# A change to a kernel

A Trainium2 kernel in raw Bass for eight cores. Each change is traced through the code before it is run; then its result is given, and at the end why.

## The inputs

From the reference program:

~~~python
kernel_name = 'mk_seq_postln_d1_jaxref_1024_c2f0b5'
def setup_inputs(seed: int = 0):
    np.random.seed(seed)
    _w = jnp.asarray
    def _L0_attn_setup():
        import jax, jax.numpy as jnp
        import numpy as np
        import math
        D = 1024
        key = jax.random.key(seed)
        ks = jax.random.split(key, 5)
        B, S = (4, 2048)
        scale = 1.0 / math.sqrt(D)
        x = jax.random.normal(ks[0], (B, S, D), dtype=jnp.float32)
        W_qkv = jax.random.normal(ks[1], (D, 3 * D), dtype=jnp.float32) * scale
        b_qkv = jax.random.normal(ks[2], (3 * D,), dtype=jnp.float32) * 0.01
        W_out = jax.random.normal(ks[3], (D, D), dtype=jnp.float32) * scale
        b_out = jax.random.normal(ks[4], (D,), dtype=jnp.float32) * 0.01
        return {'x': x, 'W_qkv': W_qkv, 'b_qkv': b_qkv, 'W_out': W_out, 'b_out': b_out}
    _L0_attn_in = _L0_attn_setup()
    def _L0_ffn_setup():
        import jax, jax.numpy as jnp
        import numpy as np
        DM, NE, ES, ESZ = (1024, 16, 4, 64)
        BATCH, SEQ = (8, 2048)
        key = jax.random.key(seed)
        k = jax.random.split(key, 5)
        scale = 0.02
        return {'x': jax.random.normal(k[0], (BATCH, SEQ, DM), dtype=jnp.float32), 'controller': jax.random.normal(k[1], (DM, NE, ES), dtype=jnp.float32) * scale, 'f1': jax.random.normal(k[2], (DM, NE, ES, ESZ), dtype=jnp.float32) * scale, 'f2': jax.random.normal(k[3], (NE, ES, ESZ, DM), dtype=jnp.float32) * scale, 'bias': jax.random.normal(k[4], (NE, ES, ESZ), dtype=jnp.float32) * scale}
    _L0_ffn_in = _L0_ffn_setup()
    _d = {
        "L0_attn_x": _L0_attn_in["x"],
        "L0_attn_W_qkv": _L0_attn_in["W_qkv"],
        "L0_attn_b_qkv": _L0_attn_in["b_qkv"],
        "L0_attn_W_out": _L0_attn_in["W_out"],
        "L0_attn_b_out": _L0_attn_in["b_out"],
        "L0_ffn_controller": _L0_ffn_in["controller"],
        "L0_ffn_f1": _L0_ffn_in["f1"],
        "L0_ffn_f2": _L0_ffn_in["f2"],
        "L0_ffn_bias": _L0_ffn_in["bias"],
    }
    _x0 = _d["L0_attn_x"]
    _d["L0_attn_x"] = jax.random.normal(jax.random.fold_in(jax.random.key(seed), 1), (8, 4096, 1024), dtype=_x0.dtype)
    del _x0
    return _d
~~~

## The kernel

This version passes the check below.

~~~python
import numpy as np
import ml_dtypes
from contextlib import ExitStack
import concourse.bass as bass
import concourse.mybir as mybir
from concourse.bass_utils import run_bass_kernel_spmd
F32 = mybir.dt.float32
BF16 = mybir.dt.bfloat16
AF = mybir.ActivationFunctionType
ALU = mybir.AluOpType
AX = mybir.AxisListType
S = 4096
D = 1024
NC = 8
ES = 64
FW = 64
G = S // 16
NT = S // 128
NH = 2 * NT
SCALE = 1.0 / 32.0
class Line:
    def __init__(self, sem):
        self.sem = sem
        self.n = 0
        self.ops = []
        self.passed = {}
    def wait(self, *tokens):
        for t in tokens:
            if t is not None and t[1] > self.passed.get(t[0], 0):
                self.passed[t[0]] = t[1]
                self.ops.append(("wait", t[0], t[1]))
    def do(self, fn):
        self.ops.append(("do", fn, None))
    def mark(self, fn):
        self.n += 1
        self.ops.append(("mark", fn, self.sem))
        return (self.sem, self.n)
def build_nc():
    nc = bass.Bass("TRN2", target_bir_lowering=False)
    def din(name, shape, dt=F32):
        return nc.dram_tensor(name, shape, dt, kind="ExternalInput").ap()
    x_d = din("x", [S, D])
    xt_d = din("xt", [D, S])
    wqt_d = din("wqt", [D, D])
    wkt_d = din("wkt", [D, D])
    wvt_d = din("wvt", [D, D])
    wo_d = din("wo", [D, D])
    bcol_d = din("bcol", [128, 24])
    bout_d = din("bout_t", [128, D])
    ctrl_d = din("ctrl", [128, NC * 128])
    f1_d = din("f1", [32 * 128, 1024])
    f2_d = din("f2", [ES * FW, D])
    fbias_d = din("fbias_t", [128, 32])
    tie_d = din("tie", [128, 136])
    glmask_d = din("glmask", [128, 8])
    ident_d = din("ident", [128, 128], BF16)
    y_d = nc.dram_tensor("y", [S, D], F32, kind="ExternalOutput").ap()
    hsp_d = nc.dram_tensor("hsp", [S, D], BF16, kind="Internal").ap()
    f1b_d = nc.dram_tensor("f1b", [32 * 128, 1024], BF16, kind="Internal").ap()
    f2b_d = nc.dram_tensor("f2b", [ES * FW, D], BF16, kind="Internal").ap()
    stack = ExitStack()
    def sb(name, shape, dt):
        return stack.enter_context(nc.sbuf_tensor(name, shape, dt))
    A = sb("arenaA", [128, 32768], BF16)
    B = sb("xT", [128, 32768], BF16)
    V = sb("vw", [128, 32768], BF16)
    WC = sb("wcrow", [128, 1024], F32)
    PC = sb("permC", [128, S], BF16)
    CB = sb("ctrlb", [128, NC * 128], BF16)
    IDT = sb("identb", [128, 128], BF16)
    FBT = sb("fbias", [128, 32], F32)
    GLM = sb("glm", [128, 8], F32)
    BC = sb("bcols", [128, 24], F32)
    BCB = sb("bcolsb", [128, 24], BF16)
    UB = sb("ubias", [128, 8], F32)
    SM = sb("small", [128, 64], F32)
    BN = sb("bnbuf", [128, 160], F32)
    PS = stack.enter_context(nc.psum_tensor("ps", [128, 4096], F32))
    def bank(i):
        return PS[:, i * 512:(i + 1) * 512]
    WV, WO, W2, AM = 0, 8192, 16384, 24576
    QP, P, PT, XR, HB, HT, RT = 0, 4096, 6144, 10240, 16384, 18432, 20480
    XRF = A[:, XR:XR + 6144].bitcast(F32)
    LGF = A[:, RT:RT + 544].bitcast(F32)
    LG = LGF[:, 0:128]
    TIE = LGF[:, 128:256]
    PEN = LGF[:, 256:264]
    GMX = LGF[:, 264:272]
    SCR = A[:, RT + 544:RT + 1568]
    PTM = A[:, 22528:24576]
    WQ, WK, STG = 0, 8192, 16384
    STF = V[:, STG:STG + 16384].bitcast(F32)
    CO = PC[:, 0:2048].bitcast(F32)
    BO = PC[:, 2048:4096].bitcast(F32)
    EPS = SM[:, 0:1]
    T, VE, C, GP, SP = Line("sT"), Line("sV"), Line("sC"), Line("sG"), Line("sS")
    chans = {}
    def dma(q, chan, dst, src, **kw):
        chans[chan] = chans.get(chan, 0) + 16
        q.ops.append(("dma", lambda e, d=dst, s=src, k=kw: e.dma_start(d, s, **k), chan))
        return (chan, chans[chan])
    def mm(out, lhsT, rhs, first, last, mark=False, **kw):
        fn = lambda e, o=out, l=lhsT, r=rhs, a=first, z=last, k=kw: e.matmul(o, l, r, start=a, stop=z, **k)
        if mark:
            return T.mark(fn)
        T.do(fn)
    def tpose(out, src, ident):
        return T.mark(lambda e, o=out, s=src, i=ident: e.transpose(o, s, i))
    def act(out, src, func, **kw):
        return C.mark(lambda e, o=out, s=src, f=func, k=kw: e.activation(o, s, f, **k))
    def ve(method, *a, **kw):
        return VE.mark(lambda e, m=method, a=a, k=kw: m(e, *a, **k))
    copy = lambda e, *a, **k: e.tensor_copy(*a, **k)
    tt = lambda e, *a, **k: e.tensor_tensor(*a, **k)
    ts = lambda e, *a, **k: e.tensor_scalar(*a, **k)
    stt = lambda e, *a, **k: e.scalar_tensor_tensor(*a, **k)
    rmax = lambda e, *a, **k: e.reduce_max(*a, **k)
    recip = lambda e, *a, **k: e.reciprocal(*a, **k)
    bns = lambda e, *a, **k: e.bn_stats(*a, **k)
    bna = lambda e, *a, **k: e.bn_aggr(*a, **k)
    mset = lambda e, *a, **k: e.memset(*a, **k)
    d_bc = dma(C, "bc", BC[:], bcol_d)
    t_eps = ve(mset, EPS, 1e-5)
    C.wait(t_eps)
    act(SM[:, 1:2], EPS, AF.Identity)
    VE.wait(d_bc)
    t_bcb = ve(copy, BCB[:], BC[:])
    def rows(src, d, col, width, dst):
        return (src[d * 128:(d + 1) * 128, col:col + width], dst)
    def halves(src, k, half, at, arena):
        return (src[k * 256:(k + 1) * 256, half * 512:half * 512 + 512].rearrange("(t p) c -> p t c", p=128),
                arena[:, at + k * 2048:at + (k + 1) * 2048].rearrange("p (t c) -> p t c", t=2)[:, :, half * 512:half * 512 + 512])
    feeds = []
    for right, left, r_at, l_at, arena in ((wkt_d, wqt_d, WK, WQ, V), (wo_d, wvt_d, WO, WV, A)):
        for k in range(4):
            for d in (2 * k, 2 * k + 1):
                feeds.append(rows(right, d, 0, 1024, arena[:, r_at + d * 1024:r_at + (d + 1) * 1024]))
            feeds.append(halves(left, k, 0, l_at, arena))
        for k in range(4):
            feeds.append(halves(left, k, 1, l_at, arena))
    for b in range(4):
        for c in range(NC):
            feeds.append(rows(xt_d, c, b * 1024, 1024, B[:, c * S + b * 1024:c * S + (b + 1) * 1024]))
    fed = [None] * len(feeds)
    def feed(j):
        src, dst = feeds[j]
        slot = STF[:, (j % 8) * 1024:(j % 8 + 1) * 1024]
        if len(dst.shape) == 3:
            slot = slot.rearrange("p (t c) -> p t c", t=2)
        if j >= 8:
            SP.wait(fed[j - 8])
        landed = dma(SP, "st%d" % (j % 8), slot, src)
        if j % 2 == 0:
            VE.wait(landed)
            fed[j] = ve(copy, dst, slot)
        else:
            C.wait(landed)
            fed[j] = act(dst, slot, AF.Identity)
    bank_free = [None] * 8
    def product(dst, left, right, first_feed, part):
        for d in range(NC):
            T.wait(fed[first_feed + d // 2 * 3 + d % 2], fed[first_feed + (12 + d // 2 if part else d // 2 * 3 + 2)])
            for r in range(4):
                for h in range(2):
                    bk = r * 2 + h
                    if d == 0:
                        T.wait(bank_free[bk])
                    row = part * 4 + r
                    done = mm(bank(bk), left(d)[:, row * 128:(row + 1) * 128],
                              right(d)[:, h * 512:(h + 1) * 512], d == 0, d == NC - 1, mark=True)
                    if d == NC - 1:
                        out = A[:, dst + row * 1024 + h * 512:dst + row * 1024 + (h + 1) * 512]
                        yield bk, done, out
    def evacuate(triples):
        toks = []
        for n, (bk, done, out) in enumerate(triples):
            if n % 2 == 0:
                VE.wait(done)
                bank_free[bk] = ve(copy, out, bank(bk))
            else:
                C.wait(done)
                bank_free[bk] = act(out, bank(bk), AF.Identity)
            toks.append(bank_free[bk])
        return toks
    wk = lambda d: V[:, WK + d * 1024:WK + (d + 1) * 1024]
    wq = lambda d: V[:, WQ + d * 1024:WQ + (d + 1) * 1024]
    wv = lambda d: A[:, WV + d * 1024:WV + (d + 1) * 1024]
    wo = lambda d: A[:, WO + d * 1024:WO + (d + 1) * 1024]
    def feed_to(n):
        while fed_n[0] < n:
            feed(fed_n[0])
            fed_n[0] += 1
    fed_n = [0]
    feed_to(13)
    am_done = evacuate(list(product(AM, wq, wk, 0, 0)))
    feed_to(22)
    GP.wait(fed[16])
    d_bo = dma(GP, "bo", BO, bout_d)
    d_cb = dma(GP, "cb", CB[:], ctrl_d)
    d_id = dma(GP, "id", IDT[:], ident_d)
    d_fb = dma(GP, "fb", FBT[:], fbias_d)
    d_gl = dma(GP, "gl", GLM[:], glmask_d)
    am_done += evacuate(list(product(AM, wq, wk, 0, 1)))
    feed_to(26)
    T.wait(t_bcb, bank_free[0], bank_free[1], bank_free[2])
    for m in range(NC):
        for d in range(NC):
            t_u = mm(bank(0)[:, m:m + 1], wk(d)[:, m * 128:(m + 1) * 128], BCB[:, d:d + 1],
                     d == 0, d == NC - 1, mark=(d == NC - 1))
    for h in range(2):
        for d in range(NC):
            t_wc = mm(bank(1 + h), BCB[:, 8 + d:9 + d].broadcast_to([128, 128]),
                      wq(d)[:, h * 512:(h + 1) * 512], d == 0, d == NC - 1, mark=(d == NC - 1))
    VE.wait(t_u)
    t_ub = ve(copy, UB[:], bank(0)[:, 0:8])
    VE.wait(t_wc)
    t_wcs = ve(copy, WC[:], PS[:, 512:3 * 512])
    bank_free[0], bank_free[1], bank_free[2] = t_ub, t_wcs, t_wcs
    feed_to(28)
    w2_done = evacuate(list(product(W2, wv, wo, 16, 0)))
    feed_to(34)
    w2_done += evacuate(list(product(W2, wv, wo, 16, 1)))
    feed_to(40)
    T.wait(bank_free[0], bank_free[1])
    for h in range(2):
        for d in range(NC):
            t_co = mm(bank(h), BCB[:, 16 + d:17 + d].broadcast_to([128, 128]),
                      wo(d)[:, h * 512:(h + 1) * 512], d == 0, d == NC - 1, mark=(d == NC - 1))
    VE.wait(t_co, d_bo)
    t_co2 = ve(tt, CO, PS[:, 0:1024], BO, ALU.add)
    bank_free[0], bank_free[1] = t_co2, t_co2
    T.wait(*w2_done)
    for t in range(NT):
        if t % 8 == 0:
            b = t // 8
            T.wait(*[fed[32 + b * 8 + c] for c in range(NC)])
        if t < 12:
            feed_to(40 + 2 * (t + 1))
        if t == 16:
            VE.wait(*fed)
        for h in range(2):
            bk = (t * 2 + h) % 8
            T.wait(bank_free[bk])
            for c in range(NC):
                done = mm(bank(bk), B[:, c * S + t * 128:c * S + (t + 1) * 128],
                          A[:, W2 + c * 1024 + h * 512:W2 + c * 1024 + (h + 1) * 512],
                          c == 0, c == NC - 1, mark=(c == NC - 1))
            VE.wait(done, t_wc)
            bank_free[bk] = ve(tt, V[:, t * 1024 + h * 512:t * 1024 + (h + 1) * 512],
                               bank(bk), CO[:, h * 512:(h + 1) * 512], ALU.add)
    v_done = t_co_used = bank_free[7]
    v_T = done
    cast_tok = [None, None]
    casts = [0]
    def cast_piece(n):
        if n < 32:
            cast_tok[0] = dma(GP, "fc1", f1b_d[n * 128:(n + 1) * 128, :], f1_d[n * 128:(n + 1) * 128, :])
        else:
            m = n - 32
            cast_tok[1] = dma(GP, "fc2", f2b_d[m * 128:(m + 1) * 128, :], f2_d[m * 128:(m + 1) * 128, :])
    XV = lambda i: XRF[:, (i % 3) * 1024:(i % 3 + 1) * 1024]
    HV = lambda i: A[:, HB + (i % 2) * 1024:HB + (i % 2 + 1) * 1024]
    HTV = lambda i: A[:, HT + (i % 2) * 1024:HT + (i % 2 + 1) * 1024]
    def sm(i, k, n=1):
        o = 4 + (i % 2) * 28 + k
        return SM[:, o:o + n]
    x_land = [None] * NT
    xr_free = [None] * NT
    c_tok = [None] * NT
    mx_tok = {}
    nb_tok = {}
    ex_tok = {}
    pt_tok = {}
    ct_tok = {}
    fac_tok = [None] * NT
    w_tok = [None] * NT
    m1_tok = [None] * NT
    m2_tok = [None] * NT
    agg_tok = [None] * NT
    rs_tok = [None] * NT
    h_tok = [None] * NT
    ht_tok = [None] * NT
    hst_tok = [None] * NT
    lgm_tok = [None] * NT
    lg_tok = [None] * NT
    prm_tok = [None] * NT
    ptr_tok = [None] * NT
    ptm_tok = [None] * NT
    d_tie = [None]
    def load_x(i):
        if i < NT:
            SP.wait(xr_free[i - 3] if i >= 3 else v_T)
            x_land[i] = dma(SP, "xr%d" % (i % 3), XV(i), x_d[i * 128:(i + 1) * 128, :])
    q_done = [None]
    def q_block(b):
        for m in range(NC):
            bk = m % 4
            T.wait(bank_free[bk])
            for c in range(NC):
                done = mm(bank(bk), A[:, AM + c * 1024 + m * 128:AM + c * 1024 + (m + 1) * 128],
                          B[:, c * S + b * 512:c * S + (b + 1) * 512], c == 0, c == NC - 1, mark=(c == NC - 1))
            q_done[0] = done
            C.wait(done)
            bank_free[bk] = act(A[:, QP + m * 512:QP + (m + 1) * 512], bank(bk), AF.Identity, bias=UB[:, m:m + 1])
        return bank_free[3]
    def scores(n):
        i, h = n // 2, n % 2
        for kb in range(4):
            T.wait(bank_free[kb])
            for c in range(NC):
                done = mm(bank(kb), A[:, QP + c * 512 + (i % 4) * 128:QP + c * 512 + (i % 4 + 1) * 128],
                          B[:, c * S + h * 2048 + kb * 512:c * S + h * 2048 + (kb + 1) * 512],
                          c == 0, c == NC - 1, mark=(c == NC - 1))
            mx_tok[n, kb] = done
    def maximum(n, kb):
        VE.wait(mx_tok[n, kb])
        mx_tok[n, kb] = ve(rmax, sm(n // 2, kb), bank(kb), AX.X)
    def row_const(i):
        VE.wait(x_land[i], t_wcs, c_tok[i - 1] if i >= 1 else None)
        c_tok[i] = ve(stt, SCR, XV(i), 1.0, WC[:], ALU.mult, ALU.mult, accum_out=sm(i, 5))
    def half_bias(n):
        i, h = n // 2, n % 2
        VE.wait(mx_tok[n, 3], ex_tok.get((n - 1, 1)))
        t = ve(rmax, sm(i, 4), sm(i, 0, 4), AX.X)
        VE.wait(t)
        t = ve(tt, sm(i, 6 + h), sm(i, 4), sm(i, 5), ALU.add)
        VE.wait(t)
        nb_tok[n] = ve(ts, sm(i, 8), sm(i, 6 + h), sm(i, 5), -SCALE, ALU.subtract, ALU.mult)
    def exponent(n):
        i, h = n // 2, n % 2
        C.wait(nb_tok[n])
        for p in range(2):
            C.wait(pt_tok.get((n - 1, p)))
            ex_tok[n, p] = act(A[:, P + p * 1024:P + (p + 1) * 1024], PS[:, p * 1024:(p + 1) * 1024], AF.Exp,
                               bias=sm(i, 8), scale=SCALE, accum_out=sm(i, 10 + 2 * h + p))
            bank_free[2 * p] = bank_free[2 * p + 1] = ex_tok[n, p]
    def turn(n):
        for p in range(2):
            SP.wait(ex_tok[n, p], ct_tok.get(n - 2))
            dst = A[:, PT + (n % 2) * 2048 + p * 1024:PT + (n % 2) * 2048 + (p + 1) * 1024].rearrange(
                "p (c r) -> p c r", c=8)
            pt_tok[n, p] = dma(SP, "pt%d" % ((n % 2) * 2 + p), dst, A[:, P + p * 1024:P + (p + 1) * 1024],
                               transpose=True)
    def context(n):
        i, h = n // 2, n % 2
        for kt in range(16):
            if kt % 8 == 0:
                T.wait(pt_tok[n, kt // 8])
            for v in range(2):
                bk = 4 + 2 * h + v
                if kt == 0:
                    T.wait(bank_free[bk])
                done = mm(bank(bk), A[:, PT + (n % 2) * 2048 + kt * 128:PT + (n % 2) * 2048 + (kt + 1) * 128],
                          V[:, (h * 16 + kt) * 1024 + v * 512:(h * 16 + kt) * 1024 + (v + 1) * 512],
                          kt == 0, kt == 15, mark=(kt == 15))
        ct_tok[n] = done
    def weights_of(i):
        VE.wait(nb_tok[2 * i], nb_tok[2 * i + 1])
        t = ve(tt, sm(i, 14), sm(i, 6), sm(i, 7), ALU.max)
        VE.wait(t)
        t = ve(ts, sm(i, 15), sm(i, 14), -SCALE, None, ALU.mult)
        C.wait(t)
        t = act(sm(i, 16, 2), sm(i, 6, 2), AF.Exp, bias=sm(i, 15), scale=SCALE)
        VE.wait(t, ex_tok[2 * i + 1, 1])
        t = ve(tt, sm(i, 18, 2), sm(i, 10, 4).rearrange("p (h t) -> p h t", t=2)[:, :, 0],
               sm(i, 10, 4).rearrange("p (h t) -> p h t", t=2)[:, :, 1], ALU.add)
        VE.wait(t)
        t = ve(tt, sm(i, 18, 2), sm(i, 18, 2), sm(i, 16, 2), ALU.mult)
        VE.wait(t)
        t = ve(tt, sm(i, 20), sm(i, 18), sm(i, 19), ALU.add)
        VE.wait(t)
        t = ve(recip, sm(i, 21), sm(i, 20))
        VE.wait(t)
        w_tok[i] = ve(ts, sm(i, 22, 2), sm(i, 16, 2), sm(i, 21), None, ALU.mult)
    def merge1(i):
        VE.wait(ct_tok[2 * i], w_tok[i], x_land[i])
        m1_tok[i] = ve(stt, XV(i), PS[:, 4 * 512:6 * 512], sm(i, 22), XV(i), ALU.mult, ALU.add)
        bank_free[4] = bank_free[5] = m1_tok[i]
    def merge2(i):
        VE.wait(ct_tok[2 * i + 1], m1_tok[i])
        m2_tok[i] = ve(stt, XV(i), PS[:, 6 * 512:8 * 512], sm(i, 23), XV(i), ALU.mult, ALU.add)
        bank_free[6] = bank_free[7] = m2_tok[i]
    def stats(i):
        VE.wait(m2_tok[i])
        o = (i % 2) * 16
        ve(bns, BN[:, o:o + 6], XV(i)[:, 0:512])
        t = ve(bns, BN[:, o + 6:o + 12], XV(i)[:, 512:1024])
        VE.wait(t)
        agg_tok[i] = ve(bna, BN[:, o + 12:o + 14], BN[:, o:o + 12])
    def rstd(i):
        o = (i % 2) * 16
        C.wait(agg_tok[i], t_eps)
        t = act(BN[:, o + 14:o + 15], BN[:, o + 13:o + 14], AF.Ln, bias=EPS)
        C.wait(t)
        rs_tok[i] = act(BN[:, o + 14:o + 15], BN[:, o + 14:o + 15], AF.Exp, scale=-0.5)
    def normal(i):
        o = (i % 2) * 16
        VE.wait(rs_tok[i], hst_tok[i - 2] if i >= 2 else None, ht_tok[i - 2] if i >= 2 else None)
        h_tok[i] = ve(ts, HV(i), XV(i), BN[:, o + 12:o + 13], BN[:, o + 14:o + 15], ALU.subtract, ALU.mult)
        xr_free[i] = h_tok[i]
    def store_h(i):
        GP.wait(h_tok[i])
        hst_tok[i] = dma(GP, "h%d" % (i % 2), hsp_d[i * 128:(i + 1) * 128, :], HV(i))
        SP.wait(h_tok[i], lgm_tok[i - 2] if i >= 2 else None)
        ht_tok[i] = dma(SP, "ht%d" % (i % 2), HTV(i).rearrange("p (c r) -> p c r", c=8), HV(i), transpose=True)
    def chosen_bank(i):
        return (3, 3) if i == NT - 1 else (6, 4)
    def logits(i):
        bk = chosen_bank(i)[0]
        T.wait(ht_tok[i], bank_free[bk], d_cb)
        for c in range(NC):
            done = mm(bank(bk)[:, 0:128], CB[:, c * 128:(c + 1) * 128], HTV(i)[:, c * 128:(c + 1) * 128],
                      c == 0, c == NC - 1, mark=(c == NC - 1))
        lgm_tok[i] = done
    def choose(i):
        bk = chosen_bank(i)[0]
        VE.wait(lgm_tok[i], d_tie[0])
        t = ve(tt, LG, bank(bk)[:, 0:128], TIE, ALU.add)
        bank_free[bk] = t
        VE.wait(t)
        l3 = LG.rearrange("p (g t) -> p g t", t=16)
        t = ve(rmax, GMX, l3, AX.X)
        VE.wait(t)
        t = ve(tt, GMX, GMX, PEN, ALU.add)
        VE.wait(t, t_co_used)
        prm_tok[i] = ve(tt, PC[:, i * 128:(i + 1) * 128].rearrange("p (g t) -> p g t", t=16), l3,
                        GMX.unsqueeze(2).broadcast_to([128, 8, 16]), ALU.is_equal)
    def turn_perm(i):
        bk = chosen_bank(i)[1]
        T.wait(prm_tok[i], bank_free[bk], d_id)
        ptr_tok[i] = tpose(bank(bk)[:, 0:64].bitcast(BF16), PC[:, i * 128:(i + 1) * 128], IDT[:])
    def keep_perm(i):
        VE.wait(ptr_tok[i])
        bk = chosen_bank(i)[1]
        v = bank(bk)[:, 0:64].bitcast(BF16).rearrange("p (q g e) -> p q e g", q=2, g=2)
        ptm_tok[i] = ve(rmax, PTM[:, i * 64:(i + 1) * 64].rearrange("p (q e) -> p q e", q=2), v, AX.X)
        bank_free[bk] = ptm_tok[i]
    SEL, INN, PB, F1S = 0, 8192, (24576, 16384), 28672
    INP, YS = (0, 16384), 24576
    YF = A[:, YS:YS + 8192].bitcast(F32)
    ST, MV, RS, SH = 32, 128, 144, 152
    hl_tok = {}
    pb_tok = {}
    g_tok = {}
    sel_tok = {}
    f1_ld = [None] * 32
    f1_tok = {}
    f2_ld = []
    in_tok = {}
    s_tok = {}
    inp_tok = {}
    sw_tok = [None] * 16
    co_tok = [None] * 64
    hr_ld = [None] * 64
    st_tok = [None] * 64
    ag_tok = [None] * NT
    ln2_tok = [None] * 8
    sh_tok = [None] * 8
    po_tok = [None] * 64
    y_dma = [None] * 64
    am_free = [None]
    def load_h(k, lo, hi, half):
        SP.wait(mx_tok[NH - 1, 3], pt_tok[NH - 1, 0], pt_tok[NH - 1, 1], *[hst_tok[t] for t in range(lo, hi)])
        cols = slice(half * 512, half * 512 + 512)
        tok = dma(SP, "hl%d" % (k + 10 * half),
                  B[:, lo * 1024:hi * 1024].rearrange("p (t d) -> p t d", d=1024)[:, :, cols],
                  hsp_d[lo * 128:hi * 128, :].rearrange("(t p) d -> p t d", p=128)[:, :, cols])
        for t in range(lo, hi):
            hl_tok[t, half] = tok
    h_parts = [(g, 4 * g, 4 * g + 4) for g in range(7)] + [(7, 28, 30), (8, 30, 31), (9, 31, 32)]
    def choices(ec, b):
        GP.wait(*[ptm_tok[t] for t in range(b * 8, b * 8 + 8)])
        GP.wait(d_gl, am_free[0])
        if ec == 1:
            GP.wait(hst_tok[NT - 1], hst_tok[NT - 2], ht_tok[NT - 1], ht_tok[NT - 2], lgm_tok[NT - 1])
        if ec >= 2:
            GP.wait(g_tok[(ec - 2) * 8 + 7, 2 * b + 1])
        o = PB[ec % 2] + b * 1024
        dst = A[:, o:o + 1024].rearrange("p (t g e i) -> p t g e i", t=8, g=2, e=16)
        src = PTM[:, b * 512:(b + 1) * 512].rearrange("p (t e) -> p t e", t=8)[:, :, ec * 16:(ec + 1) * 16]
        for g in range(2):
            pb_tok[ec, b] = GP.mark(lambda e, d=dst[:, :, g], s=src, g=g: e.tensor_tensor(
                d, s.unsqueeze(3).broadcast_to([128, 8, 16, 4]),
                GLM[:, g * 4:(g + 1) * 4].unsqueeze(1).unsqueeze(1).broadcast_to([128, 8, 16, 4]), ALU.mult))
    def gather(u, b, q):
        ec, c = u // 8, u % 8
        bk = b % 4 if u >= 3 or b >= 6 else b % 3
        T.wait(bank_free[bk], pb_tok[ec, b // 2])
        for k in range(4):
            t = b * 4 + k
            T.wait(hl_tok[t, c // 4])
            o = PB[ec % 2] + t * 128
            done = mm(bank(bk)[:, k * 128:(k + 1) * 128],
                      B[:, t * 1024 + c * 128:t * 1024 + (c + 1) * 128], A[:, o:o + 128],
                      k == 0, k == 3, mark=(k == 3))
        g_tok[u, b] = done
        src = bank(bk).rearrange("p (t x i) -> p x t i", t=4, i=4)
        o = SEL + (u % 2) * 4096
        dst = A[:, o:o + 4096].rearrange("p (x b t i) -> p x b t i", x=32, b=8, i=4)[:, :, b]
        q.wait(done, f1_tok.get((u - 2, b >= 6)))
        if q is C:
            tok = act(dst, src, AF.Identity)
        else:
            tok = ve(copy, dst, src)
        bank_free[bk] = tok
        sel_tok[u, b] = tok
    def load_f1(u):
        SP.wait(am_free[0], cast_tok[0], f1_tok.get((u - 4, True)))
        o = F1S + (u % 4) * 1024
        f1_ld[u] = dma(SP, "f1%d" % (u % 4), A[:, o:o + 1024], f1b_d[u * 128:(u + 1) * 128, :])
    def product1(u, parts=(0, 1)):
        ec, c = u // 8, u % 8
        lo, hi = (0 if 0 in parts else 96), (128 if 1 in parts else 96)
        T.wait(f1_ld[u], *[sel_tok[u, b] for b in range(lo // 16, hi // 16)])
        o = F1S + (u % 4) * 1024
        sel = A[:, SEL + (u % 2) * 4096:SEL + (u % 2 + 1) * 4096].rearrange("p (g e n) -> p g e n", g=2, e=16)
        for pl in range(8):
            if c == 0 and pl % 2 == 0:
                T.wait(bank_free[4 + pl // 2])
            out = PS[:, 2048 + pl * 256:2048 + (pl + 1) * 256].rearrange("p (g n) -> p g n", g=2)
            for r in range(2):
                pos = 4 * (pl // 2) + 2 * r + pl % 2
                done = mm(out[64 * r:64 * r + 64, :, lo:hi], A[:, o + (pl * 2 + r) * 64:o + (pl * 2 + r + 1) * 64],
                          sel[:, :, pos, lo:hi], c == 0 and pl % 2 == 0 and lo == 0, c == 7 and pl % 2 == 1,
                          mark=(pl == 7 and r == 1))
        for k in parts:
            f1_tok[u, k == 1] = done
    def rectify(ec):
        for pl in range(8):
            pr = ec * 8 + pl
            q = C if (pl // 2) % 2 == 0 else VE
            q.wait(f1_tok[ec * 8 + 7, True], d_fb)
            src = PS[:, 2048 + pl * 256:2048 + (pl + 1) * 256].rearrange("p (g b i) -> p g b i", g=2, b=4)
            dst = A[:, INN + pr * 256:INN + (pr + 1) * 256].rearrange("p (b g i) -> p g b i", g=2, b=4)
            if q is C:
                tok = act(dst, src, AF.Relu, bias=FBT[:, pr:pr + 1])
            else:
                tok = ve(ts, dst, src, FBT[:, pr:pr + 1], 0.0, ALU.add, ALU.max)
            in_tok[pr] = tok
            bank_free[4 + pl // 2] = tok
    def load_f2(k):
        SP.wait(ct_tok[NH - 1], cast_tok[1])
        f2_ld.append(dma(SP, "f2%d" % k, V[:, k * 4096:(k + 1) * 4096].rearrange("p (r d) -> p r d", d=1024),
                         f2b_d[k * 512:(k + 1) * 512, :].rearrange("(r p) d -> p r d", p=128)))
    def made_in(j, k):
        return (k % (4 if j < 3 else 2)) * 2
    def product2(j, k):
        if j > 15:
            return
        b, dq, b0 = j // 4, j % 4, made_in(j, k)
        T.wait(bank_free[b0], bank_free[b0 + 1])
        for m in range(2):
            for h in range(2):
                for r in range(2):
                    pr = h * 16 + 2 * k + m
                    T.wait(f2_ld[pr // 4], in_tok[pr])
                    lo, hi = 64 * r, 64 * r + 64
                    done = mm(PS[64 * h:64 * h + 64, (b0 + r) * 512 + m * 256:(b0 + r) * 512 + (m + 1) * 256],
                              A[lo:hi, INN + pr * 256 + b * 64:INN + pr * 256 + (b + 1) * 64],
                              V[lo:hi, pr * 1024 + dq * 256:pr * 1024 + (dq + 1) * 256],
                              m == 0, m == 1, mark=(m == 1 and h == 1 and r == 1))
        s_tok[j, k] = done
    def product2_out(j, k, q):
        b0 = made_in(j, k)
        src = PS[:, b0 * 512:b0 * 512 + 1024].rearrange("p (e d w) -> p d e w", e=4, w=2)
        o = INP[j % 2]
        dst = A[:, o:o + 8192].rearrange("p (d e w) -> p d e w", e=32, w=2)[:, :, 4 * k:4 * k + 4]
        q.wait(s_tok[j, k], sw_tok[j - 2] if j >= 2 else None, f1_tok[31, True], g_tok[31, 7])
        if q is C:
            tok = act(dst, src, AF.Identity)
        else:
            tok = ve(copy, dst, src)
        bank_free[b0] = bank_free[b0 + 1] = tok
        inp_tok[j, k] = tok
    def swap(j):
        VE.wait(*[inp_tok[j, k] for k in range(8)])
        VE.wait(g_tok[31, 7], co_tok[(j // 2 - 2) * 8 + 7] if j >= 4 else None)
        o, half = INP[j % 2], j // 2 % 2
        src = A[:, o:o + 8192].bitcast(F32).rearrange("p (d g w) -> p d g w", g=16, w=2)
        dst = B[:, half * 16384:(half + 1) * 16384].bitcast(F32).rearrange("p (g d w) -> p d g w", g=16, w=2)
        sw_tok[j] = ve(lambda e, *a: e.transpose(*a), dst[:, (j % 2) * 128:(j % 2 + 1) * 128], src)
    def place(m):
        s, i = m // 8, m % 8
        return s // 2, i, s % 2, s // 2 * 8 + i
    def summed_in(m):
        return m % 4 if 56 <= m < 60 else 4 + m % 4
    def hrv(m):
        if m >= 56:
            return A[:, INP[1] + (m - 56) * 512:INP[1] + (m - 55) * 512]
        return CB[:, (m % 2) * 512:(m % 2 + 1) * 512]
    def load_hr(m):
        b, i, half, t = place(m)
        SP.wait(lgm_tok[NT - 1], sw_tok[15] if m >= 56 else co_tok[m - 2] if m >= 2 else None)
        hr_ld[m] = dma(SP, "hr%d" % (m % 2 if m < 56 else m - 54), hrv(m), hsp_d[t * 128:(t + 1) * 128, half * 512:(half + 1) * 512])
    def combine(m):
        b, i, half, t = place(m)
        bk = summed_in(m)
        T.wait(bank_free[bk], hr_ld[m], sw_tok[m // 8 * 2], sw_tok[m // 8 * 2 + 1])
        mm(bank(bk), IDT[:], hrv(m), True, False)
        vals = B[:, half * 16384:(half + 1) * 16384].rearrange("p (g d k w) -> p g d k w", g=16, k=2, w=2)
        for k in range(4):
            done = mm(bank(bk)[32 * k:32 * k + 32, :], PC[:, t * 128 + k * 32:t * 128 + (k + 1) * 32],
                      vals[:, 2 * i + k // 2, :, k % 2], False, True, mark=(k == 3), tile_position=(0, 32 * k))
        co_tok[m] = done
        if m + 2 < 56:
            load_hr(m + 2)
    def stats2(m):
        b, i, half, t = place(m)
        o = ST + i * 12 + half * 6
        VE.wait(co_tok[m], ag_tok[t - 8] if t >= 8 else None)
        st_tok[m] = ve(bns, BN[:, o:o + 6], bank(summed_in(m)))
        if half:
            VE.wait(st_tok[m], st_tok[m - 8], po_tok[m - 16] if m >= 16 else None, first_tok[m - 16] if m >= 16 else None)
            ag_tok[t] = ve(bna, BN[:, MV + i * 2:MV + i * 2 + 2], BN[:, ST + i * 12:ST + i * 12 + 12])
    def rstd2(g):
        b, q = g // 2, g % 2
        C.wait(*[ag_tok[b * 8 + q * 4 + i] for i in range(4)])
        C.wait(*[po_tok[max((b - 1) * 16 + 8 + q * 4 + i, 0)] for i in range(4)])
        if b:
            C.wait(*[first_tok[(b - 1) * 16 + 8 + q * 4 + i] for i in range(4)])
        rs = BN[:, RS + q * 4:RS + q * 4 + 4]
        var = BN[:, MV:MV + 16].rearrange("p (i w) -> p i w", w=2)[:, q * 4:q * 4 + 4, 1]
        k = act(rs, var, AF.Ln, bias=EPS)
        C.wait(k)
        ln2_tok[g] = act(rs, rs, AF.Exp, scale=-0.5)
    def shift2(g):
        b, q = g // 2, g % 2
        mean = BN[:, MV:MV + 16].rearrange("p (i w) -> p i w", w=2)[:, q * 4:q * 4 + 4, 0]
        VE.wait(ln2_tok[g])
        sh_tok[g] = ve(stt, BN[:, SH + q * 4:SH + q * 4 + 4], mean, -1.0, BN[:, RS + q * 4:RS + q * 4 + 4],
                       ALU.mult, ALU.mult)
    first_tok = [None] * 64
    def finish2(m):
        b, i, half, t = place(m)
        first = YF[:, i * 512:(i + 1) * 512]
        bk = summed_in(m)
        if not half:
            C.wait(st_tok[m], y_dma[m - 16] if m >= 16 else f1_tok[31, True])
            po_tok[m] = act(first, bank(bk), AF.Identity)
        else:
            o = MV + i * 2
            if m >= 56:
                second = A[:, i * 1024:(i + 1) * 1024].bitcast(F32)
                C.wait(sh_tok[t // 4], sw_tok[14])
            else:
                second = WC[:, (m % 2) * 512:(m % 2 + 1) * 512]
                C.wait(sh_tok[t // 4], y_dma[last_second[m % 2]] if last_second[m % 2] else c_tok[NT - 1])
                last_second[m % 2] = m
            po_tok[m] = act(second, bank(bk), AF.Identity, scale=BN[:, RS + i:RS + i + 1], bias=BN[:, SH + i:SH + i + 1])
            SP.wait(po_tok[m])
            y_dma[m] = dma(SP, "yb%d" % (m % 2 if m < 56 else m - 54), y_d[t * 128:(t + 1) * 128, 512:1024], second)
            VE.wait(sh_tok[t // 4], po_tok[m - 8])
            first_tok[m] = ve(ts, first, first, BN[:, o:o + 1], BN[:, RS + i:RS + i + 1], ALU.subtract, ALU.mult)
            GP.wait(first_tok[m])
            y_dma[m - 8] = dma(GP, "ya%d" % i, y_d[t * 128:(t + 1) * 128, 0:512], first)
        bank_free[bk] = po_tok[m]
    last_second = [None, None]
    SP.wait(v_T)
    d_tie[0] = dma(SP, "tie", LGF[:, 128:264], tie_d)
    for i in range(3):
        load_x(i)
    T.wait(t_ub, v_done)
    q_block(0)
    row_const(0)
    T.wait(bank_free[3])
    scores(0)
    for kb in range(4):
        maximum(0, kb)
    half_bias(0)
    exponent(0)
    turn(0)
    for n in range(NH + 2):
        e = n + 1
        if e < NH:
            if e % 8 == 0:
                T.wait(q_block(e // 8))
                am_free[0] = q_done[0]
            scores(e)
        first = n >= 1 and n % 2 == 1 and (n - 1) // 2 < NT
        second = n >= 2 and n % 2 == 0 and (n - 2) // 2 < NT
        if first:
            merge1((n - 1) // 2)
        if second:
            merge2((n - 2) // 2)
        if e < NH:
            maximum(e, 0)
        if second:
            stats((n - 2) // 2)
            rstd((n - 2) // 2)
        if e < NH:
            maximum(e, 1)
        if n >= 3 and n % 2 == 1:
            choose((n - 3) // 2)
        if n >= 4 and n % 2 == 0:
            keep_perm((n - 4) // 2)
        if second:
            normal((n - 2) // 2)
            store_h((n - 2) // 2)
            load_x((n - 2) // 2 + 3)
        if e < NH:
            maximum(e, 2)
            maximum(e, 3)
            if e % 2 == 0:
                row_const(e // 2)
            half_bias(e)
            exponent(e)
            if e % 2 == 1:
                weights_of(e // 2)
            turn(e)
        if n < NH:
            GP.wait(ct_tok.get(n - 1))
            while casts[0] < min(64, (n + 1) * 64 // 52):
                cast_piece(casts[0])
                casts[0] += 1
            context(n)
        if n == 58:
            for u in range(4):
                load_f1(u)
            for b in range(3):
                choices(0, b)
        if e == NH - 1:
            for part in h_parts[:9]:
                load_h(*part, 0)
        if n == NH:
            load_h(*h_parts[9], 0)
            for part in h_parts:
                load_h(*part, 1)
            for b in range(6):
                gather(0, b, C)
            product1(0, (0,))
            for b in range(6):
                gather(1, b, C if b % 2 == 0 else VE)
        if n >= 2 and n % 2 == 0 and (n - 2) // 2 < NT:
            logits((n - 2) // 2)
        if n == NH:
            product1(1, (0,))
        if n == NH + 1:
            for b in range(6):
                gather(2, b, C)
        if n >= 3 and n % 2 == 1:
            turn_perm((n - 3) // 2)
    keep_perm(NT - 1)
    product1(2, (0,))
    choices(0, 3)
    for u in range(3):
        gather(u, 6, C)
        gather(u, 7, VE)
        if u > 0:
            product1(u - 1, (1,))
    for u in range(3, 33):
        if u < 32 and u % 8 == 3 and u // 8 < 3:
            for b in range(4):
                choices(u // 8 + 1, b)
        if u < 32:
            for b in range(4):
                gather(u, b, C if b % 2 == 0 else VE)
        product1(u - 1, (1,) if u == 3 else (0, 1))
        if u < 32:
            for b in range(4, 8):
                gather(u, b, C if b % 2 == 0 or (u % 2 == 0 and b == 7) else VE)
        if u + 3 < 32 or u == 3:
            for w in range(4 if u == 3 else u + 3, u + 4):
                load_f1(w)
        if u % 3 == 0 and u // 3 <= 8:
            load_f2(u // 3 - 1)
        if u % 8 == 0:
            rectify(u // 8 - 1)
    load_hr(0)
    load_hr(1)
    product2(0, 0)
    for j in range(17):
        make, new, old = j < 16, j >= 3, j >= 4
        norm = old and (j - 4) % 4 >= 2
        g = (j - 4) // 4 * 2 + (j - 4) % 2
        if norm:
            rstd2(g)
        for k in range(8):
            if make:
                product2(*((j, k + 1) if k < 7 else (j + 1, 0)))
                product2_out(j, k, VE if j < 3 and k % 2 == 0 else C)
            if k == 0 and norm:
                shift2(g)
            if k == 2 and j > 0:
                swap(j - 1)
                if j == 16:
                    for m in range(56, 64):
                        load_hr(m)
            if new and 2 <= k <= 5:
                combine((j - 3) * 4 + k - 2)
            if old and 1 <= k <= 4:
                finish2((j - 4) * 4 + k - 1)
        if new:
            for i in range(4):
                stats2((j - 3) * 4 + i)
    for m in range(56, 60):
        combine(m)
    for m in range(52, 56):
        finish2(m)
    for m in range(60, 64):
        combine(m)
    for m in range(56, 60):
        stats2(m)
    rstd2(6)
    stats2(60)
    stats2(61)
    shift2(6)
    for m in (56, 57):
        finish2(m)
    stats2(62)
    stats2(63)
    rstd2(7)
    for m in (58, 59):
        finish2(m)
    shift2(7)
    for m in range(60, 64):
        finish2(m)
    for c, v in chans.items():
        GP.wait((c, v))
    for q in (T, VE, C):
        GP.wait((q.sem, q.n))
    names = [q.sem for q in (T, VE, C, GP, SP)] + list(chans)
    sems = {s: stack.enter_context(nc.semaphore(s)) for s in names}
    def run(q, e):
        for kind, a, b in q.ops:
            if kind == "wait":
                e.wait_ge(sems[a], b)
            elif kind == "do":
                a(e)
            elif kind == "mark":
                a(e).then_inc(sems[b], 1)
            else:
                a(e).then_inc(sems[b], 16)
    block = stack.enter_context(nc.Block())
    with stack:
        block.tensor(lambda e: run(T, e))
        block.vector(lambda e: run(VE, e))
        block.scalar(lambda e: run(C, e))
        block.gpsimd(lambda e: run(GP, e))
        block.sync(lambda e: run(SP, e))
    return nc
def _lay_out(W_qkv, b_qkv, W_out, b_out, controller, f1, f2, fbias):
    f32 = lambda a: np.asarray(a, np.float32)
    cc = np.ascontiguousarray
    w = f32(W_qkv)
    b = f32(b_qkv)
    half, place = np.meshgrid(np.arange(2), np.arange(32), indexing="ij")
    es_at = ((half * 16 + 2 * (place // 4) + place % 2) * 2 + (place // 2) % 2)
    rows = np.repeat(es_at[:, None, :], 2, axis=1).reshape(128)
    ctrl = f32(controller).reshape(NC, 128, ES)[:, :, rows].transpose(1, 0, 2).reshape(128, NC * 128)
    tie = np.tile(np.linspace(0.0, 1e-6, 16, dtype=np.float32), (128, 8))
    parity = np.arange(128)[:, None] // 32 % 2
    pen = np.where(np.arange(8)[None, :] % 2 == parity, 0.0, 1e30).astype(np.float32)
    tie = np.concatenate([tie, pen], axis=1)
    group = np.array([(j % 4) * 2 + j // 4 for j in range(8)])
    return {
        "wqt": cc(w[:, 0:D].T), "wkt": cc(w[:, D:2 * D].T), "wvt": cc(w[:, 2 * D:3 * D].T),
        "wo": cc(f32(W_out)),
        "bcol": cc(b.reshape(24, 128).T),
        "bout_t": cc(np.tile(f32(b_out), (128, 1))),
        "ctrl": cc(ctrl),
        "f1": cc(f32(f1).reshape(NC, 128, 4, 1024).transpose(2, 0, 1, 3).reshape(32 * 128, 1024)),
        "f2": cc(f32(f2).reshape(ES * FW, D)),
        "fbias_t": cc(f32(fbias).reshape(32, 128).T),
        "tie": cc(tie),
        "glmask": cc((np.arange(128)[:, None] // 16 == group[None, :]).astype(np.float32)),
        "ident": cc(np.eye(128, dtype=ml_dtypes.bfloat16)),
    }
def kernel(L0_attn_x, L0_attn_W_qkv, L0_attn_b_qkv, L0_attn_W_out, L0_attn_b_out,
           L0_ffn_controller, L0_ffn_f1, L0_ffn_f2, L0_ffn_bias):
    x = np.asarray(L0_attn_x, dtype=np.float32)
    shared = _lay_out(L0_attn_W_qkv, L0_attn_b_qkv, L0_attn_W_out, L0_attn_b_out,
                      L0_ffn_controller, L0_ffn_f1, L0_ffn_f2, L0_ffn_bias)
    nc = build_nc()
    in_maps = []
    for b in range(x.shape[0]):
        m = dict(shared)
        m["x"] = np.ascontiguousarray(x[b])
        m["xt"] = np.ascontiguousarray(x[b].T)
        in_maps.append(m)
    res = run_bass_kernel_spmd(nc, in_maps, core_ids=list(range(x.shape[0])))
    return np.stack([np.asarray(r["y"], np.float32) for r in res.results], axis=0)
~~~

## The check

Each version is built for the chip and then run in the instruction-level simulator with its race detector on. The run must end, and the outputs must be finite and agree with the reference within bounds. A version can fail by a data race, a semaphore race, a deadlock, NaN or inf, wrong values, a read of memory that it has not written, or a refusal by the build. The simulator fills memory that was never written with NaN and refuses most reads of bytes that still belong to an earlier tile.

## Change 1, to the kernel above

~~~diff
--- before.py
+++ after.py
@@ -586,11 +586,11 @@
         return m % 4 if 56 <= m < 60 else 4 + m % 4
     def hrv(m):
         if m >= 56:
-            return A[:, INP[1] + (m - 56) * 512:INP[1] + (m - 55) * 512]
+            return A[:, INP[0] + (m - 56) * 512:INP[0] + (m - 55) * 512]
         return CB[:, (m % 2) * 512:(m % 2 + 1) * 512]
     def load_hr(m):
         b, i, half, t = place(m)
-        SP.wait(lgm_tok[NT - 1], sw_tok[15] if m >= 56 else co_tok[m - 2] if m >= 2 else None)
+        SP.wait(lgm_tok[NT - 1], sw_tok[14] if m >= 56 else co_tok[m - 2] if m >= 2 else None)
         hr_ld[m] = dma(SP, "hr%d" % (m % 2 if m < 56 else m - 54), hrv(m), hsp_d[t * 128:(t + 1) * 128, half * 512:(half + 1) * 512])
     def combine(m):
         b, i, half, t = place(m)
@@ -604,6 +604,21 @@
         co_tok[m] = done
         if m + 2 < 56:
             load_hr(m + 2)
+    def combine_last(m, part):
+        b, i, half, t = place(m)
+        bk = summed_in(m)
+        if part == 0:
+            T.wait(bank_free[bk], st_tok[m - 8] if m >= 60 else None, hr_ld[m], sw_tok[14])
+            mm(bank(bk), IDT[:], hrv(m), True, False)
+        else:
+            T.wait(sw_tok[15])
+        vals = B[:, 16384:32768].rearrange("p (g d k w) -> p g d k w", g=16, k=2, w=2)
+        for k in range(4):
+            done = mm(bank(bk)[32 * k:32 * k + 32, part * 256:(part + 1) * 256],
+                      PC[:, t * 128 + k * 32:t * 128 + (k + 1) * 32],
+                      vals[:, 2 * i + k // 2, part * 128:(part + 1) * 128, k % 2], False, part == 1,
+                      mark=(k == 3), tile_position=(0, 32 * k))
+        co_tok[m] = done
     def stats2(m):
         b, i, half, t = place(m)
         o = ST + i * 12 + half * 6
@@ -623,6 +638,43 @@
         k = act(rs, var, AF.Ln, bias=EPS)
         C.wait(k)
         ln2_tok[g] = act(rs, rs, AF.Exp, scale=-0.5)
+    def pair_last(i):
+        C.wait(ag_tok[24 + i], ag_tok[25 + i], po_tok[40 + i], po_tok[41 + i], first_tok[40 + i], first_tok[41 + i])
+        rs = BN[:, RS + i:RS + i + 2]
+        mv = BN[:, MV:MV + 16].rearrange("p (i w) -> p i w", w=2)
+        k = act(rs, mv[:, i:i + 2, 1], AF.Ln, bias=EPS)
+        C.wait(k)
+        rs_last[i] = act(rs, rs, AF.Exp, scale=-0.5)
+        VE.wait(rs_last[i])
+        sh_last[i] = ve(stt, BN[:, SH + i:SH + i + 2], mv[:, i:i + 2, 0], -1.0, rs, ALU.mult, ALU.mult)
+    rs_last = {}
+    sh_last = {}
+    def keep_last(m):
+        b, i, half, t = place(m)
+        C.wait(co_tok[m], y_dma[m - 16])
+        po_tok[m] = act(YF[:, i * 512:(i + 1) * 512], bank(summed_in(m)), AF.Identity)
+        bank_free[summed_in(m)] = po_tok[m]
+    def second_last(m):
+        b, i, half, t = place(m)
+        o = INP[0] + 4096 + i * 1024 if i < 4 else INP[1] + (i - 4) * 1024
+        out = A[:, o:o + 1024].bitcast(F32)
+        C.wait(sh_last[i // 2 * 2], sw_tok[14] if i < 4 else sw_tok[15])
+        po_tok[m] = act(out, bank(summed_in(m)), AF.Identity, scale=BN[:, RS + i:RS + i + 1],
+                        bias=BN[:, SH + i:SH + i + 1])
+        SP.wait(po_tok[m])
+        y_dma[m] = dma(SP, "yb%d" % (m - 54), y_d[t * 128:(t + 1) * 128, 512:1024], out)
+    def first_last(m, q):
+        b, i, half, t = place(m)
+        first = YF[:, i * 512:(i + 1) * 512]
+        if q is C:
+            C.wait(sh_last[i // 2 * 2], po_tok[m - 8])
+            tok = act(first, first, AF.Identity, scale=BN[:, RS + i:RS + i + 1], bias=BN[:, SH + i:SH + i + 1])
+        else:
+            VE.wait(rs_last[i // 2 * 2], po_tok[m - 8])
+            tok = ve(ts, first, first, BN[:, MV + i * 2:MV + i * 2 + 1], BN[:, RS + i:RS + i + 1],
+                     ALU.subtract, ALU.mult)
+        GP.wait(tok)
+        y_dma[m - 8] = dma(GP, "ya%d" % i, y_d[t * 128:(t + 1) * 128, 0:512], first)
     def shift2(g):
         b, q = g // 2, g % 2
         mean = BN[:, MV:MV + 16].rearrange("p (i w) -> p i w", w=2)[:, q * 4:q * 4 + 4, 0]
@@ -639,16 +691,12 @@
             po_tok[m] = act(first, bank(bk), AF.Identity)
         else:
             o = MV + i * 2
-            if m >= 56:
-                second = A[:, i * 1024:(i + 1) * 1024].bitcast(F32)
-                C.wait(sh_tok[t // 4], sw_tok[14])
-            else:
-                second = WC[:, (m % 2) * 512:(m % 2 + 1) * 512]
-                C.wait(sh_tok[t // 4], y_dma[last_second[m % 2]] if last_second[m % 2] else c_tok[NT - 1])
-                last_second[m % 2] = m
+            second = WC[:, (m % 2) * 512:(m % 2 + 1) * 512]
+            C.wait(sh_tok[t // 4], y_dma[last_second[m % 2]] if last_second[m % 2] else c_tok[NT - 1])
+            last_second[m % 2] = m
             po_tok[m] = act(second, bank(bk), AF.Identity, scale=BN[:, RS + i:RS + i + 1], bias=BN[:, SH + i:SH + i + 1])
             SP.wait(po_tok[m])
-            y_dma[m] = dma(SP, "yb%d" % (m % 2 if m < 56 else m - 54), y_d[t * 128:(t + 1) * 128, 512:1024], second)
+            y_dma[m] = dma(SP, "yb%d" % (m % 2), y_d[t * 128:(t + 1) * 128, 512:1024], second)
             VE.wait(sh_tok[t // 4], po_tok[m - 8])
             first_tok[m] = ve(ts, first, first, BN[:, o:o + 1], BN[:, RS + i:RS + i + 1], ALU.subtract, ALU.mult)
             GP.wait(first_tok[m])
@@ -782,38 +830,45 @@
                 shift2(g)
             if k == 2 and j > 0:
                 swap(j - 1)
-                if j == 16:
-                    for m in range(56, 64):
-                        load_hr(m)
             if new and 2 <= k <= 5:
                 combine((j - 3) * 4 + k - 2)
             if old and 1 <= k <= 4:
                 finish2((j - 4) * 4 + k - 1)
-        if new:
+        if new and make:
             for i in range(4):
                 stats2((j - 3) * 4 + i)
+        if j == 15:
+            for m in range(56, 64):
+                load_hr(m)
     for m in range(56, 60):
-        combine(m)
+        combine_last(m, 0)
+    for m in range(56, 60):
+        combine_last(m, 1)
     for m in range(52, 56):
-        finish2(m)
+        keep_last(m)
+    for i in (0, 2):
+        stats2(56 + i)
+        stats2(57 + i)
+    for m in range(52, 56):
+        stats2(m)
+    for i in (0, 2):
+        pair_last(i)
+        second_last(56 + i)
+        second_last(57 + i)
     for m in range(60, 64):
-        combine(m)
+        combine_last(m, 0)
+        combine_last(m, 1)
     for m in range(56, 60):
-        stats2(m)
-    rstd2(6)
-    stats2(60)
-    stats2(61)
-    shift2(6)
-    for m in (56, 57):
-        finish2(m)
-    stats2(62)
-    stats2(63)
-    rstd2(7)
-    for m in (58, 59):
-        finish2(m)
-    shift2(7)
-    for m in range(60, 64):
-        finish2(m)
+        first_last(m, C)
+    for i in (4, 6):
+        stats2(56 + i)
+        stats2(57 + i)
+    for i in (4, 6):
+        pair_last(i)
+        second_last(56 + i)
+        second_last(57 + i)
+        first_last(56 + i, VE)
+        first_last(57 + i, VE)
     for c, v in chans.items():
         GP.wait((c, v))
     for q in (T, VE, C):
~~~

### Trace

**Step 1. The hunks.**
- `hrv`: for m≥56 the residual rows move from `INP[1]` to `INP[0]`, A columns 0..4096.
- `load_hr`: the SP wait for m≥56 becomes `sw_tok[14]`.
- `combine_last`: new PE group in `summed_in(m)`, banks 0-3 for m=56..59 and banks 4-7 for m=60..63, split into two 256-column parts.
- `pair_last`: ACT Ln and Exp on `BN[RS+i:+2]`, then a VE stt into `BN[SH+i:+2]`.
- `keep_last`: ACT copies bank 4..7 to `YF`, waiting on `co_tok[m]` and `y_dma[m-16]`.
- `second_last`: ACT writes A at 4096+i·1024 (i<4) or 16384+(i-4)·1024, then SP DMAs on `yb2..yb9`.
- `first_last`: normalises `YF` on ACT or VE, then a GP DMA on `ya{i}`.
- `finish2`: the m≥56 branch is removed.
- Schedule: `stats2` in the loop needs `make`, so m=52..55 leave the loop; `load_hr(56..63)` moves to the end of j=15; the tail is reordered.

**Step 2. The hr loads into A 0..4096.** Who last read `INP[0]`? `product2_out(14,k)` writes A 0..8192 and `swap(14)` reads it, issued at j=15, k=2. At the end of j=15 `sw_tok[14]` is set, and `swap(14)` waited on every `inp_tok[14,k]`. No j=16 product exists: `make` is false and `product2` returns on `if j > 15`. Eight loads of 512 columns fill 0..4096, each on its own semaphore `hr2..hr9`. The SP wait on `sw_tok[14]` orders them.

**Step 3. `combine_last` operands.** `swap(14)` has `half = 14//2%2 = 1` and writes d 0..127 of `B[16384:32768]`; `swap(15)` writes d 128..255. Part 0 reads d 0..127 after `sw_tok[14]`, part 1 reads d 128..255 after `sw_tok[15]`. The moving operand is 128×2 = 256 columns and matches the output `part*256:(part+1)*256`. The identity matmul has `start=True` over all 512 columns and 128 partitions, so all bits are set and both parts accumulate. Banks 0-3: `bank_free` holds the ACT tokens of `product2_out` (banks 2,3 from k=7 of j=15), and T waits on them. Ordered.

**Step 4. The tail as queued, with old and new order for banks 4..7.** At j=16, `combine(52..55)` writes banks 4+52%4 = 4, then 5, 6, 7. In the passing version `stats2(52..55)` followed on VE, and `finish2(m)` began with `C.wait(st_tok[m], ...)`. So the VE read of a bank finished before the ACT read began. Now `new and make` is false at j=16, and the tail holds:
- ACT: `keep_last(52..55)`, then `pair_last(0)` and the rest.
- VE: `swap(15)`, `first_tok[...]` none for half 0, `stats2(56..59)` with their `bna`, then `stats2(52..55)`.

The wait removed with the old path is `st_tok[m]`.

**Step 5. Is ACT's read of bank 4 ordered against VE's read of bank 4?** `keep_last(52)` waits `C.wait(co_tok[52], y_dma[36])`: a PE token and a GP DMA token. No VE token later than those already passed. `stats2(52)` waits `VE.wait(co_tok[52], ag_tok[t-8])` with t=28, so `ag_tok[20]`, a VE token.

Could earlier VE waits order it? Before `stats2(52)` come `stats2(56..59)`. For m=56: `VE.wait(co_tok[56], ag_tok[16])`, then `VE.wait(st_tok[56], st_tok[48], po_tok[40], first_tok[40])`. The ACT tokens waited on are `po_tok[40..43]`, far earlier than `po_tok[52]`. The PE token `co_tok[59]` comes from `combine_last(59,1)`. The T waits up to there are `bank_free[0..3]`, `hr_ld`, `sw_tok[14]`, `sw_tok[15]`. `bank_free[0..3]` are ACT tokens from j=15, traced before `keep_last`. `combine(55)` waited `bank_free[7]` = `po_tok[51]`, still before `po_tok[52]`. So no chain runs from `po_tok[52..55]` to `stats2(52..55)`.

In the other direction, ACT first waits on a VE token past `st_tok[52]` nowhere before `keep_last`. `pair_last(0)` comes later and waits on `ag_tok[24]`, `ag_tok[25]`, which precede `st_tok[52]` anyway.

Both engines thus read all 128 partitions of banks 4, 5, 6, 7 unordered. The Trainium skill, page "PSUM — Partial Sum Buffer", states that two different engines on one bank and quadrant at once raise `PSUM_COLLISION`, a ScalarE read against a VectorE read included, and that colliding readers mostly get wrong data. It also warns to guard by bank, not by address. This is an unordered bank conflict, four times over, independent of timing.

**Step 6. Reuse of banks 4..7 by `combine_last(60..63,0)`.** It waits `bank_free[bk]` = `po_tok[52..55]` from `keep_last` and `st_tok[m-8]` = `st_tok[52..55]`. Both readers finish before the PE overwrites. This line shows the write was guarded against both reads, but it does not order the reads against each other.

**Step 7. Banks 0-3 and the last reads.** `stats2(56+i)` reads bank i on VE; `second_last(56+i)` reads it on ACT after `sh_last`, a VE token later than `st_tok[56..59]`. For i=4..7, `sh_last[4]` follows `stats2(60..63)` on VE. Closed by `C.wait(sh_last[i // 2 * 2], ...)`.

**Step 8. `BN` statistics.** `stats2(56)` aggregates `st_tok[48]` (j=15 statistics, m=48..51) and `st_tok[56]`. `stats2(60)` waits `st_tok[52]`, set by then. `stats2(52)` overwrites `ST+48..` after `ag_tok[20]`. In `pair_last(i)`, `RS` is rewritten after `po_tok[40+i]`, `first_tok[40+i]` and the neighbours; these exist from `finish2` at j=14, 15. The old `shift2` reads of `RS` precede `ag_tok[24+i]` on VE. `SH` is rewritten after `rs_last`, which followed `po_tok[40+i]`. At j=16, `(16-4)%4 = 0`, so no `rstd2(6)` runs in the loop. No fault here.

**Step 9. `second_last` and `first_last` buffers.** For i<4 the outputs span A 4096..8192, clear of the hr rows and behind `sw_tok[14]`. For i≥4 they span 16384..20480, behind `sw_tok[15]`, below `YS` = 24576. `first_last(56..59, C)` waits `po_tok[48..51]` and computes x·rs + (−mean·rs), equal to the old form. `first_last(60..63, VE)` waits `po_tok[52..55]` from `keep_last`. `keep_last` rewrites `YF` slot i after `y_dma[36..39]`, set by `finish2(44..47)`. `ya{i}` has one DMA in flight per slot.

**Step 10. Deadlock.** T's `combine_last(60,0)` needs `po_tok[52]` and `st_tok[52]`; both depend only on earlier PE work. ACT's `pair_last(4)` needs `ag_tok[28]`, which needs `co_tok[60]`, already queued on T. VE's `sh_last[0]` needs `rs_last[0]`, which needs `ag_tok[24..25]`, earlier on VE. No cycle appears.

**Step 11. Weighing.** The data paths, shapes and accumulation check out, and no refusal or hang was found. One fault stands: the ACT copy in `keep_last(52..55)` and the VE `bn_stats` in `stats2(52..55)` touch banks 4..7 with no semaphore between them, because `st_tok[m]` was dropped. The check counts a PSUM bank conflict as a data race. The remaining doubt is whether the detector flags read against read; the skill page treats it as a collision. The forecast is a data race on bank 4.

Verdict before the run: it fails with a data race (chance of passing: 27 in 100).

### Result

The version failed with a data race.

~~~text
PsumBankConflict: PSUM bank conflict (core 0): DVE READ(ps) and the earlier Activation READ(ps) both use PSUM bank 4, partitions 0-31, and nothing orders them: the earlier instruction is Activation instruction #683 and engine DVE is only synchronized with Activation instructions through #682.
Prior Instruction I-14407 : ACT Activation out=[dt.float32@arenaA_set+14336:[[16384, 128], [1, 512]]] in=[dt.float32@ps_set+2048:[[4096, 128], [1, 512]], 0, 1, 0] func=ActivationFunctionType.Identity  update:S[sC]++1
Current Instruction I-12909 : DVE BNStats out=[dt.float32@bnbuf_set+80:[[160, 128], [1, 6]]] in=[dt.float32@ps_set+2048:[[4096, 128], [1, 512]]]  update:S[sV]++1
~~~

## Trying a fix

Step 5 found this fault. Activation instruction #683 is `keep_last(52)`, whose input at `ps_set+2048` is bank 4; the DVE BNStats into `bnbuf_set+80` is `stats2(52)`, synchronized only through #682. The repair must order both readers for m=52..55. A `po_tok[m]` wait on VE keeps the new queue order.

~~~diff
--- before.py
+++ after.py
@@ -851,4 +851,5 @@
         stats2(57 + i)
     for m in range(52, 56):
+        VE.wait(po_tok[m])
         stats2(m)
     for i in (0, 2):
~~~

Each VE read of banks 4 to 7 now follows the ACT copy of that bank. The copies need only `co_tok[52..55]` and `y_dma[36..39]`, all independent of this wait, and stand before `pair_last(0)` on ACT, so no cycle arises. Banks 0 to 3 and the later reads of banks 4 to 7 are already ordered by `sh_last`. The remaining risk is a second fault in the rewritten tail that the first one hid, which looks small. Chance of passing: 88 in 100.

The patched version passed the check.

The run confirms the patch for the simulator; the patched version was not run on a chip. The patch cures the fault: each `bn_stats` of `stats2(52..55)` starts after the `keep_last` copy of the same bank. It gives up only the freedom of those two reads to come in either order, and keeps the change whole. Queueing `stats2(52..55)` ahead of `keep_last` and waiting for `st_tok[m]` there would also order them.

## Why change 1 failed

The rule is in the Trainium skill, "PSUM — Partial Sum Buffer": two engines on one bank and quadrant at once collide, reads against reads included. In the passing kernel `C.wait(st_tok[m], ...)` in `finish2` ordered the two reads, and the change dropped that wait for m=52..55. On a chip, overlapping reads raise `PSUM_COLLISION` and mostly return wrong data, by that page (not run).

The trace in hindsight. The forecast before the first run was right, and step 5 decided it. Its chain also gives the number in the message: `combine(55)` waited for `po_tok[51]`, VE then waited for `co_tok[59]`, which comes later on PE, and `po_tok[51]` is the last ACT instruction queued before `keep_last(52)`. The result settles the doubt of step 11: read against read is flagged. The patched version passed with one added line in the tail, which waits once for each of m=52..55.

To carry over. When a PSUM evacuation is rewritten or moved, list every engine that reads or writes each bank and 32-partition quadrant between two matmul groups. For each pair of accesses by different engines, two reads included, find the wait or chain of waits that orders one after the other. If both only wait for the same matmul, that does not order them.
